# A change to a kernel

A Trainium2 kernel in raw Bass. Each change is traced through the code before it is run; then its result is given, and at the end why.

## The inputs

The reference program's inputs, by name, type and shape:

~~~text
L0_attn_a_inputs_q: float32 [8, 512, 256]
L0_attn_a_Wq: float32 [256, 256]
L0_attn_a_bq: float32 [256]
L0_attn_a_Wk: float32 [256, 256]
L0_attn_a_bk: float32 [256]
L0_attn_a_Wv: float32 [256, 256]
L0_attn_a_bv: float32 [256]
L0_attn_a_Wo: float32 [256, 256]
L0_attn_a_bo: float32 [256]
L0_attn_b_in_proj_w: float32 [1024, 256]
L0_attn_b_conv_w: float32 [512, 512, 4]
L0_attn_b_conv_b: float32 [512]
L0_attn_b_dt_w: float32 [512, 512]
L0_attn_b_dt_b: float32 [512]
L0_attn_b_A_log: float32 [512, 16]
L0_attn_b_D: float32 [512]
L0_attn_b_B_w: float32 [16, 512]
L0_attn_b_C_w: float32 [16, 512]
L0_attn_b_out_w: float32 [256, 512]
L0_ffn_Wr: float32 [256, 8]
L0_ffn_br: float32 [8]
L0_ffn_W1: float32 [8, 256, 512]
L0_ffn_b1: float32 [8, 512]
L0_ffn_W2: float32 [8, 512, 256]
L0_ffn_b2: float32 [8, 256]
~~~

## The kernel

This version passes the check below. Parts that the changes do not touch are left out, as marked.

~~~python
from contextlib import ExitStack
import concourse.bass as bass
from concourse import mybir
P = 128
BATCH, SEQ, D = 8, 512, 256
TOK = BATCH * SEQ
NCH = TOK // P
CPB = SEQ // P
KD = D // P
HEAD = 16
HPT = P // HEAD
E, HID = 8, 512
KH = HID // P
DI, NS, TAPS = 512, 16, 4
KI = DI // P
TILES = NCH + E - 1
TURNS = TILES // 2
XB = 8
XT = XB // 2
PAD = TAPS - 1
# ... lines 21 to 23 left out
I32 = mybir.dt.int32
U32 = mybir.dt.uint32
ALU = mybir.AluOpType
ACT = mybir.ActivationFunctionType
AX = mybir.AxisListType
ds = bass.DynSlice
RC, RA, AHEAD = 2, 5, 3
SLOTS = NS * KI
PAIRS, PE_PAIRS = NS // 2, 3
# ... lines 33 to 54 left out
CLIP_AT = (36, 44, 50, 56)
WT_AT = (39, 46, 52, 58)
BTC_AT = 41
GATE_AT = (45, 51, 57, 60)
# ... lines 59 to 73 stand in the diff
        def S(name):
            if name not in sems:
                sems[name] = ctx.enter_context(nc.semaphore(name))
# ... lines 77 to 85 stand in the diff
        ident = cst[:, C_ID:C_ID + P]
        tri, ones = cst[:, C_TRI:C_TRI + P], cst[:, C_ONE:C_ONE + P]
        blk = cst[:, C_BLK:C_BLK + P]
        heads = cst[:, C_BLK:C_BLK + P].rearrange("p (h m) -> p h m", h=HPT)[:, :, 0]
        tapw = sb("tapw", [P, TAPS, KD, DI])
        zw = sb("zw", [P, KD, DI])
        dtw = sb("dtw", [P, KI, DI])
        bcw = sb("bcw", [P, KI, 2 * NS])
        outw = sb("outw", [P, KI, D])
        a_neg = sb("a_neg", [P, KI, NS])
        mvec = sb("mvec", [P, 3, KI])
        far = sb("far", [P, KI * NS])
        far_sum = sb("far_sum", [P, 1])
        far_flag = sb("far_flag", [P, 1], I32)
        m_bt = [sb(f"m_bt{i}", [P, CPB, NS]) for i in range(2)]
# ... lines 101 to 109 stand in the diff
                self.at = at
            def take(self, n):
                v = arena[:, self.at:self.at + n]
                self.at += n
                assert self.at <= AR, self.at
                return v
        fs = Space(0)
        w1 = fs.take(E * KD * HID).rearrange("p (e k h) -> p e k h", e=E, k=KD)
        w2 = fs.take(E * KH * D).rearrange("p (e k d) -> p e k d", e=E, k=KH)
        b2 = fs.take(E * D).rearrange("p (e d) -> p e d", e=E)
        FEED = fs.at
        s = Space(FEED)
# ... lines 122 to 127 left out
        a_xt = s.take(KD * SEQ).rearrange("p (k t) -> p k t", k=KD)
        a_eq = s.take(KD * SEQ).rearrange("p (k t) -> p k t", k=KD)
        a_rq = s.take(KD * SEQ).rearrange("p (k t) -> p k t", k=KD)
        a_qf = s.take(KD * SEQ).rearrange("p (k t) -> p k t", k=KD)
        a_k = s.take(CPB * D).rearrange("p (c d) -> p c d", c=CPB)
        a_ek = s.take(CPB * D).rearrange("p (c d) -> p c d", c=CPB)
        a_v = s.take(CPB * KD * (P + 1)).rearrange("p (c k n) -> p c k n", c=CPB, k=KD)
        a_kv = s.take(KD * (P + HPT)).rearrange("p (k n) -> p k n", k=KD)
# ... lines 136 to 161 stand in the diff
        m_u = [u.rearrange("p (k t) -> p k t", k=KI) for u in u_raw]
        m_xn = [u[:, 0:CPB * D].rearrange("p (c d) -> p c d", c=CPB) for u in u_raw]
        m_dt = [s.take(KI * SEQ).rearrange("p (k t) -> p k t", k=KI) for _ in range(2)]
        m_sz = s.take(KI * SEQ).rearrange("p (k t) -> p k t", k=KI)
        m_xt = [s.take(KD * (SEQ + PAD)).rearrange("p (k t) -> p k t", k=KD) for _ in range(2)]
        m_wt = [s.take(CPB * DI).rearrange("p (c d) -> p c d", c=CPB) for _ in range(2)]
        m_dbt = [s.take(CPB * DI).rearrange("p (c d) -> p c d", c=CPB) for _ in range(2)]
        m_a = [s.take(SEQ) for _ in range(RA)]
        m_he = [s.take(KI * SEQ).rearrange("p (k t) -> p k t", k=KI) for _ in range(3)]
        m_ho = [s.take(KI * SEQ).rearrange("p (k t) -> p k t", k=KI) for _ in range(2)]
# ... lines 172 to 178 stand in the diff
        def row(c):
            return ds(c, 1) if not isinstance(c, int) else slice(c, c + 1)
        def load_ffn(eng, r):
            for e in range(E):
                eng.dma_start(w1[:, e], T["W1"][e].rearrange("(k p) h -> p k h", p=P)).then_inc(S(f"ld_ffn{r}"), 16)
                eng.dma_start(w2[:, e], T["W2"][e].rearrange("(k p) d -> p k d", p=P)).then_inc(S(f"ld_ffn{r}"), 16)
            eng.dma_start(b2, T["b2"].partition_broadcast(P)).then_inc(S(f"ld_ffn{r}"), 16)
        LD_FFN = 16 * (2 * E + 1)
        @block.sync
        def _(sp):
            xin = T["x"].rearrange("b (c p) d -> p b c d", p=P)
            for b in range(BATCH):
                if b == 1:
                    sp.dma_start(cst[:, :], T["cst"]).then_inc(S("ld_cst"), 16)
# ... lines 193 to 226 stand in the diff
                sp.dma_start(x[:, b * CPB:(b + 1) * CPB, :],
                             x_mid[b * SEQ:(b + 1) * SEQ].rearrange("(c p) d -> p c d", p=P))\
                    .then_inc(S(f"ld_mid{min(b, 1)}"), 16)
            for b in range(BATCH):
                sp.wait_ge(S("m_bchi"), b + 1)
                sp.dma_start(c_rows[b % 2], m_bc[NS:2 * NS, :]).then_inc(S("m_cst"), 16)
                sp.wait_ge(S("m_cst"), 16 * (b + 1))
                for n in range(NS):
# ... lines 235 to 261 stand in the diff
                g.tensor_tensor(xv, xv, bo.unsqueeze(1).to_broadcast([P, CPB, D]), ALU.add).then_inc(S("a_bias"), 1)
            g.wait_ge(S("ld_a"), 16 * 7)
# ... lines 264 to 284 stand in the diff
                g.memset(xt[:, :, 0:PAD], 0.0).then_inc(S("m_zero"), 1)
            def c_product(i):
                h = m_ho[i // 2 % 2] if i % 2 else m_he[i // 2 % 3]
                g.wait_ge(S("m_scan"), KI * (i + 1))
                g.wait_ge(S(f"m_cl{i % RC}"), 16 * (i // RC + 1))
                g.tensor_tensor(h, h, m_c[i % RC].unsqueeze(1).to_broadcast([P, KI, SEQ]), ALU.mult)\
                    .then_inc(S("m_cp"), 1)
            for pair in range(BATCH * NS // 2):
                c_product(2 * pair)
# ... lines 294 to 300 stand in the diff
            a.dma_start(wqkv[:, :, 0:D], T["Wq"].rearrange("(k p) n -> p k n", p=P)).then_inc(S("ld_a"), 16)
            a.dma_start(wqkv[:, :, D:2 * D], T["Wk"].rearrange("(k p) n -> p k n", p=P)).then_inc(S("ld_a"), 16)
            a.dma_start(wqkv[:, :, 2 * D:3 * D], T["Wv"].rearrange("(k p) n -> p k n", p=P)).then_inc(S("ld_a"), 16)
            a.dma_start(wo, T["Wo"].rearrange("(k p) n -> p k n", p=P)).then_inc(S("ld_a"), 16)
            a.dma_start(bkv, T["bkv"].partition_broadcast(P)).then_inc(S("ld_a"), 16)
            a.dma_start(bo, T["bo"].partition_broadcast(P)).then_inc(S("ld_a"), 16)
            a.dma_start(bq, T["bq"]).then_inc(S("ld_a"), 16)
            a.dma_start(wr[:, :, :], T["Wr"].rearrange("(k p) e -> p k e", p=P)).then_inc(S("ld_r"), 16)
            a.dma_start(br[:, :], T["br"].partition_broadcast(P)).then_inc(S("ld_r"), 16)
            a.dma_start(b1t[:, :, :], T["b1"]).then_inc(S("ld_r"), 16)
            a.wait_ge(S("ld_x1"), 16 * (BATCH - 1))
            for dst, name in ((zw, "zw"), (dtw, "dtw"), (bcw, "bcw"), (outw, "outw")):
                a.dma_start(dst[:, :, :], T[name].rearrange("(k p) n -> p k n", p=P)).then_inc(S("ld_m"), 16)
            a.dma_start(a_neg[:, :, :], T["A_log"]).then_inc(S("ld_m"), 16)
            a.dma_start(mvec[:, :, :], T["mvec"]).then_inc(S("ld_m"), 16)
            def xt_copy(b):
                a.wait_ge(S("a_tr"), b + 1)
                if not (isinstance(b, int) and b == 0):
                    a.wait_ge(S("a_kvp"), CPB * b)
                for k in range(KD):
                    last = a.activation(a_xt[:, k, :], ps[k][:, :], ACT.Copy)
                last.then_inc(S("a_xt"), 1)
            def attention(b, before, more):
                a.wait_ge(S("a_q"), b + 1)
                if not (isinstance(b, int) and b == 0):
# ... lines 326 to 330 left out
                if before:
                    o_copy(b - 1)
                a.wait_ge(S("a_kb"), CPB * b + CPB)
                if not (isinstance(b, int) and b == 0):
# ... lines 335 to 338 left out
            def o_copy(b):
                a.wait_ge(S("a_otr"), b + 1)
                if not (isinstance(b, int) and b == 0):
                    a.wait_ge(S("a_ymm"), b)
                for k in range(KD):
                    last = a.activation(a_ot[:, k, :], ps[2 + k][:, :], ACT.Copy)
                last.then_inc(S("a_ot"), 1)
            a.wait_ge(S("ld_a"), 16 * 7)
            xt_copy(0)
            attention(0, False, True)
            with a.Fori(1, BATCH - 1) as b:
# ... lines 350 to 355 stand in the diff
                    if b >= 2:
                        a.wait_ge(S("f_lgmm"), BATCH * r + b - 1)
                    for k in range(KD):
                        last = a.activation(f_xt[b % 2][:, k, :], ps[2 * (b % 2) + k][:, :], ACT.Copy)
                    last.then_inc(S("f_xt"), 1)
# ... lines 361 to 371 stand in the diff
                    a.activation(a_neg[:, :, :], a_neg[:, :, :], ACT.Copy, scale=-1.0).then_inc(S("m_aexp"), 1)
                    a.activation(mvec[:, 1, :], mvec[:, 1, :], ACT.Copy, scale=0.5).then_inc(S("m_aexp"), 1)
                def xt(par, n):
                    a.wait_ge(S(f"f{r}_tr{par}"), n + 1)
                    a.wait_ge(S(f"f{r}_h{par}"), n)
                    a.activation(t_xt[par], ps[par][:, 0:KD * P].rearrange("p (k t) -> p k t", k=KD), ACT.Copy)\
# ... lines 378 to 385 left out
                def expert(j):
                    return a.value_load(tile_e[0:1, ds(j, 1)] if not isinstance(j, int) else tile_e[0:1, j:j + 1],
                                        min_val=0, max_val=E - 1)
                H = TILES // 2
                a.wait_ge(S("f_pos"), r + 1)
                xt(0, 0)
                xt(1, 0)
                def turn(i, more):
                    relu(expert(2 * i), 0, i)
                    xt(0, i + 1)
                    relu(expert(2 * i + 1), 1, i)
                    if more:
                        xt(1, i + 1)
                turn(0, True)
                with a.Fori(1, H - 1) as i:
                    turn(i, True)
# ... lines 402 to 407 stand in the diff
                    if n >= 2:
                        a.wait_ge(S("m_y0"), KI * (n - 1))
                i = CPB * n + c
                a.activation(m_xn[n % 2][:, c, :], x[:, i, :], ACT.Identity, bias=nw[2][:, i:i + 1],
                             scale=rstd[:, i:i + 1]).then_inc(S("m_xn"), 1)
            def m_xtcopy(n, k):
                a.wait_ge(S("m_xtr"), KD * n + k + 1)
                a.activation(m_xt[n % 2][:, k, PAD:], ps[XT_BANK[k]][:, :], ACT.Copy).then_inc(S("m_xtc"), 1)
# ... lines 416 to 419 left out
            def m_bchi(n):
# ... lines 421 to 423 left out
                a.activation(m_bc[0:2 * NS, :], ps[BC_BANK][0:2 * NS, :], ACT.Copy).then_inc(S("m_bchi"), 1)
            def m_utevac(n, o):
                a.wait_ge(S("m_utr"), KI * n + o + 1)
                a.activation(m_wt[n % 2][:, :, o * P:(o + 1) * P],
                             ps[UT_BANK[o]][:, :].rearrange("p (c d) -> p c d", c=CPB), ACT.Copy)\
                    .then_inc(S("m_utc"), 1)
            def m_thevac(n, o):
# ... lines 431 to 434 left out
                a.activation(dt, dt, ACT.Copy, bias=0.5, scale=0.5).then_inc(S("m_dt0"), 1)
# ... lines 436 to 448 left out
            def m_input(i, c):
                b, n = i // NS, i % NS
# ... lines 451 to 455 left out
                a.activation(m_dbt[i % 2][:, c, :], m_wt[b % 2][:, c, :], ACT.Copy, bias=1e-6,
# ... lines 457 to 496 left out
        def _(v):
            chain = S("v_chain")
            count = [0]
            def link(ins):
                count[0] += 1
                ins.then_inc(chain, 1)
                v.wait_ge(chain, count[0])
# ... lines 504 to 536 left out
            def a_kvbias(b):
                if not (isinstance(b, int) and b == 0):
                    v.wait_ge(S("a_kvmm"), b)
                for c in range(CPB):
# ... lines 541 to 543 left out
                    v.tensor_tensor(a_k[:, c, :], ps[4 + c % 2][:, 0:D], bkv[:, 0:D], ALU.add).then_inc(S("a_kb"), 1)
# ... lines 545 to 550 left out
            def a_normalise(b):
# ... lines 552 to 563 left out
                for bank, u0, n in AT_BANKS:
                    g = ps[bank][:, 0:n * (P + HPT)].rearrange("p (u n) -> p u n", u=n)
                    last = v.tensor_tensor(o[:, u0:u0 + n], g[:, :, 0:P].rearrange("p u (h m) -> p u h m", h=HPT),
                                           a_nr[:, u0 * HPT:(u0 + n) * HPT].rearrange("p (u h) -> p u h", u=n)
                                           .unsqueeze(3).to_broadcast([P, n, HPT, HEAD]), ALU.mult)
                last.then_inc(S("a_o"), 1)
            def a_qfeature(b):
                v.wait_ge(S("a_eq"), b + 1)
                if not (isinstance(b, int) and b == 0):
                    v.wait_ge(S("a_at"), b)
                v.scalar_tensor_tensor(out=a_qf, in0=a_eq, scalar=1.0, in1=a_rq, op0=ALU.min, op1=ALU.add)\
                    .then_inc(S("a_qf"), 1)
            def a_mask(b):
                v.wait_ge(S("a_kvmm"), b + 1)
                for k in range(KD):
                    g = ps[4][:, k * (P + 1):(k + 1) * (P + 1)]
                    v.tensor_tensor(a_kv[:, k, 0:P], g[:, 0:P], blk, ALU.mult)
                    last = v.tensor_scalar(a_kv[:, k, P:P + HPT], heads, g[:, P:P + 1], None, ALU.mult)
                last.then_inc(S("a_mask"), 1)
            def a_update(b):
                v.wait_ge(S("a_ymm"), b + 1)
                v.wait_ge(S("a_bias"), b + 1)
                for h in range(2):
                    c = CPB * b + 2 * h
                    xv = x[:, ds(c, 2) if not isinstance(b, int) else slice(c, c + 2), :]
                    last = v.tensor_tensor(xv, ps[6 + h][:, :].rearrange("p (c d) -> p c d", c=2), xv, ALU.add)
# ... lines 590 to 593 left out
                last.then_inc(S("a_xupd"), 1)
            def attention(b, before, more):
                if more:
                    a_norm(b + 1)
                if before:
# ... lines 599 to 602 left out
                if before:
# ... lines 604 to 608 left out
            v.wait_ge(S("ld_x1"), 16 * (BATCH - 1))
            first_stats(CPB, NCH)
            v.wait_ge(S("ld_a"), 16 * 7)
            v.wait_ge(S("ld_cst"), 16)
            v.wait_ge(S("a_vone"), 1)
            attention(0, False, True)
            with v.Fori(1, BATCH - 1) as b:
                attention(b, True, True)
# ... lines 617 to 623 stand in the diff
                for b in range(BATCH):
                    if b >= 2:
                        v.wait_ge(S("f_tr"), BATCH * r + b - 1)
                    for c in range(CPB):
                        last = ln_apply(f_xn[b % 2][:, c, :], CPB * b + c)
                    last.then_inc(S("f_xn"), 1)
# ... lines 630 to 635 left out
                v_log = ps[7][:, 0:NCH * E].rearrange(ce, e=E)
                link(v.tensor_tensor(lg, v_log, br[:, :].unsqueeze(1).to_broadcast([P, NCH, E]), ALU.add))
                link(v.tensor_reduce(r_mx, lg, AX.X, ALU.max))
                top = r_mx.unsqueeze(2).to_broadcast([P, NCH, E])
                link(v.tensor_tensor(eq, lg, top, ALU.is_equal))
                v.tensor_tensor(lg, lg, top, ALU.subtract).then_inc(S("f_lg"), 1)
                link(v.tensor_tensor(eq, eq, cst[:, C_DESC:C_DESC + E].unsqueeze(1).to_broadcast([P, NCH, E]), ALU.mult))
                link(v.tensor_reduce(r_m2, eq, AX.X, ALU.max))
                v.tensor_tensor(oh, eq, r_m2.unsqueeze(2).to_broadcast([P, NCH, E]), ALU.is_equal)\
                    .then_inc(S("f_oh"), 1)
                v.wait_ge(S("f_ex"), r + 1)
                link(v.tensor_reduce(r_se, ex, AX.X, ALU.add))
                link(v.reciprocal(r_mx, r_se))
                link(v.tensor_copy(pmax, r_mx))
                v.wait_ge(S("f_rank"), r + 1)
                link(v.tensor_copy(tot, ps[6][:, 0:NCH * E].rearrange("p (c e) -> p e c", e=E)))
                link(v.tensor_tensor_scan(out=r_cum, data0=cst[:, C_RST:C_RST + E * NCH], data1=r_tot, initial=0.0,
                                          op0=ALU.mult, op1=ALU.add))
                link(v.tensor_tensor(r_cmp.rearrange(ec, e=E), cum[:, :, NCH - 1:NCH].to_broadcast([P, E, NCH]),
                                     cst[:, C_THR:C_THR + NCH].unsqueeze(1).to_broadcast([P, E, NCH]), ALU.is_gt))
                link(v.tensor_reduce(r_tl, r_cmp.rearrange(ec, e=E), AX.X, ALU.add))
                link(v.tensor_tensor_scan(out=r_te, data0=ones[:, 0:E], data1=r_tl, initial=0.0,
                                          op0=ALU.mult, op1=ALU.add))
                v.tensor_tensor(r_ba, r_te, r_tl, ALU.subtract)
                link(v.tensor_tensor(cum, cum, tot, ALU.subtract))
                link(v.tensor_scalar(r_ba, r_ba, float(P), -1.0, ALU.mult, ALU.add))
                link(v.tensor_tensor(cum, cum, r_ba.unsqueeze(2).to_broadcast([P, E, NCH]), ALU.add))
                link(v.tensor_tensor(pm, ps[5][:, 0:NCH * E].rearrange(ce, e=E), r_cum.rearrange("p (e c) -> p c e", e=E),
# ... lines 664 to 687 stand in the diff
                    e = v.value_load(tile_e[0:1, ds(j, 1)] if not isinstance(j, int) else tile_e[0:1, j:j + 1],
                                     min_val=0, max_val=E - 1)
                    v.wait_ge(S(f"f{r}_ymm{par}"), k + 1)
                    if not (isinstance(k, int) and k == 0):
# ... lines 692 to 727 stand in the diff
                first_stats(lo, hi)
                v.scalar_tensor_tensor(out=nw[2][:, lo:hi], in0=mean[:, lo:hi], scalar=-1.0, in1=rstd[:, lo:hi],
                                       op0=ALU.mult, op1=ALU.mult).then_inc(S("m_stat0"), 1)
            m_stats(0, CPB)
            v.wait_ge(S("m_aexp"), 3)
            link(v.tensor_scalar(far[:, :], a_neg[:, :, :].rearrange("p k s -> p (k s)"), -5.0, None, ALU.is_lt))
            v.tensor_reduce(far_sum[:, :], far[:, :], AX.X, ALU.add).then_inc(S("m_far"), 1)
            v.wait_ge(S("m_farsum"), 1)
            link(v.tensor_copy(far_flag[:, :], ps[7][:, 0:1]))
# ... lines 737 to 739 left out
            def m_btcopy(n):
                v.wait_ge(S("m_btr"), n + 1)
                v.tensor_copy(m_bt[n % 2][:, :, :], ps[BT_BANK][:, :].rearrange("p (c j) -> p c j", c=CPB)[:, :, 0:NS])\
                    .then_inc(S("m_btc"), 1)
            def m_weigh(n, o):
# ... lines 745 to 747 left out
                v.tensor_tensor(w, ps[DTT_BANK[o]][:, :].rearrange("p (c d) -> p c d", c=CPB), w, ALU.mult)\
                    .then_inc(S("m_wt"), 1)
            def m_gate(b, o):
                v.wait_ge(S("m_zth"), KI * b + o + 1)
                v.scalar_tensor_tensor(out=m_sz[:, o, :], in0=m_sz[:, o, :], scalar=1.0,
                                       in1=ps[Z_BANK[o]][:, :], op0=ALU.add, op1=ALU.mult).then_inc(S("m_sz"), 1)
            def m_skip(b, k):
                v.wait_ge(S("m_nsum"), KI * (PE_PAIRS * (b + 1) - 1) + k + 1)
                v.scalar_tensor_tensor(out=ps[4 + k][:, :], in0=m_u[b % 2][:, k, :], scalar=mvec[:, 2, k:k + 1],
                                       in1=ps[4 + k][:, :], op0=ALU.mult, op1=ALU.add).then_inc(S("m_y0"), 1)
            def m_add(pair, k):
# ... lines 759 to 765 left out
                v.tensor_tensor(ps[4 + k][:, :], ps[4 + k][:, :], m_he[pair % 3][:, k, :], ALU.add)\
                    .then_inc(S("m_add"), 1)
            def m_final(b, k):
                v.wait_ge(S("m_add"), KI * ((PAIRS - PE_PAIRS) * (b + 1) - 1) + k + 1)
                v.wait_ge(S("m_sz"), KI * b + k + 1)
                v.scalar_tensor_tensor(out=m_sz[:, k, :], in0=ps[4 + k][:, :], scalar=0.5, in1=m_sz[:, k, :],
                                       op0=ALU.mult, op1=ALU.mult).then_inc(S("m_y"), 1)
            def m_update(b, h, bank):
# ... lines 774 to 776 left out
                v.tensor_tensor(xv, ps[bank][:, :].rearrange("p (c d) -> p c d", c=2), xv, ALU.add)\
                    .then_inc(S("m_xupd"), 1)
                if h == 0:
                    return
                v.wait_ge(S("m_xupd"), 2 * b + 2)
# ... lines 782 to 791 left out
            def m_scan(g, clip):
# ... lines 793 to 807 left out
                v.tensor_tensor_scan(out=h[:, k, :], data0=m_a[g % RA], data1=ps[2 + g % 2][:, :],
                                     initial=0.0, op0=ALU.mult, op1=ALU.add).then_inc(S("m_scan"), 1)
# ... lines 810 to 844 left out
        def _(t):
# ... lines 846 to 870 left out
            def a_attend(b):
                t.wait_ge(S("a_qf"), b + 1)
                t.wait_ge(S("a_mask"), b + 1)
                if not (isinstance(b, int) and b == 0):
                    t.wait_ge(S("a_xadd"), b)
                for bank, u0, n in AT_BANKS:
                    for u in range(u0, u0 + n):
                        c, k = u // KD, u % KD
                        at = (u - u0) * (P + HPT)
                        last = t.matmul(ps[bank][:, at:at + P + HPT], a_qf[:, k, c * P:(c + 1) * P], a_kv[:, k, :],
# ... lines 881 to 903 left out
            def attention(b, before, more):
                a_query(b)
                if before:
                    a_attend(b - 1)
                a_keyvalue(b)
                if before:
# ... lines 910 to 914 left out
            t.wait_ge(S("ld_cst"), 16)
# ... lines 916 to 919 left out
            with t.Fori(1, BATCH - 1) as b:
                attention(b, True, True)
            attention(BATCH - 1, True, False)
# ... lines 923 to 928 stand in the diff
                    t.wait_ge(S("a_xupd"), BATCH)
                else:
                    t.wait_ge(S("m_stat"), BATCH)
                for b in range(BATCH):
                    t.wait_ge(S("f_xn"), BATCH * r + b + 1)
                    if b >= 2:
                        t.wait_ge(S("f_xt"), BATCH * r + b - 1)
                    for k in range(KD):
                        for c in range(CPB):
                            last = turned(ps[2 * (b % 2) + k][:, c * P:(c + 1) * P], f_xn[b % 2][:, c, :], k, c)
# ... lines 939 to 941 left out
                logits(r, BATCH - 1)
                t.wait_ge(S("f_oh"), r + 1)
                t.matmul(ps[5][:, 0:NCH * E], tri, r_oh, start=True, stop=True)
# ... lines 945 to 961 stand in the diff
                        t.wait_ge(S(f"f{r}_xt{par}"), n)
                    for k in range(KD):
                        last = turned(ps[par][:, k * P:(k + 1) * P], t_n[par], k, 0)
                    last.then_inc(S(f"f{r}_tr{par}"), 1)
                def expert(j):
                    return t.value_load(tile_e[0:1, ds(j, 1)] if not isinstance(j, int) else tile_e[0:1, j:j + 1],
# ... lines 968 to 983 left out
                def second(j, par, n):
                    e = expert(j)
                    t.wait_ge(S(f"f{r}_relu{par}"), n + 1)
                    t.wait_ge(S(f"f{r}_y{par}"), n)
# ... lines 988 to 992 left out
                H = TILES // 2
                t.wait_ge(S(f"ld_ffn{r}"), LD_FFN)
                t.wait_ge(S("f_pos"), r + 1)
# ... lines 996 to 998 left out
                def turn(i, more):
                    turn_hidden(0, i)
                    first(2 * i + 1, 1, i)
                    tr(0, i + 1)
                    second(2 * i, 0, i)
                    turn_hidden(1, i)
                    first(2 * i + 2, 0, i + 1)
                    if more:
                        tr(1, i + 1)
                    second(2 * i + 1, 1, i)
                turn(0, True)
                with t.Fori(1, H - 1) as i:
                    turn(i, True)
                turn(H - 1, False)
                turn_hidden(0, H)
                second(TILES - 1, 0, H)
            def logits(r, b):
                t.wait_ge(S("f_xt"), BATCH * r + b + 1)
                for c in range(CPB):
                    j = (CPB * b + c) * E
                    for k in range(KD):
                        last = t.matmul(ps[7][:, j:j + E], f_xt[b % 2][:, k, c * P:(c + 1) * P], wr[:, k, :],
# ... lines 1021 to 1026 stand in the diff
                    if n:
                        t.wait_ge(S("m_wt"), KI * n)
                elif n >= 2:
                    t.wait_ge(S("m_sz"), KI * (n - 1))
# ... lines 1031 to 1033 left out
            def m_conv(n, o, i):
                if o == 0 and i == 0:
                    t.wait_ge(S("m_xtc"), KD * n + 1)
                if o == 0 and i == TAPS:
# ... lines 1038 to 1040 left out
                d, k = i // TAPS, i % TAPS
                mm = t.matmul(ps[CONV_BANK[o]][:, :], tapw[:, k, d, o * P:(o + 1) * P], m_xt[n % 2][:, d, k:k + SEQ],
                              start=(i == 0), stop=(i == TAPS * KD - 1))
                if i == TAPS * KD - 1:
# ... lines 1045 to 1050 left out
            def m_bcmm(n, k):
                if k == 0:
                    t.wait_ge(S("m_utc"), KI * (n + 1))
                mm = t.matmul(ps[BC_BANK][0:2 * NS, :], bcw[:, k, :], m_u[n % 2][:, k, :], start=(k == 0), stop=(k == KI - 1))
                if k == KI - 1:
                    mm.then_inc(S("m_bcmm"), 1)
            def m_dtmm(n, o, k):
                if k == 0:
                    if o == 0 and n >= 2:
                        t.wait_ge(S("m_xupd"), 2 * (n - 2) + 1)
# ... lines 1061 to 1074 left out
            def m_bturn(n):
                t.wait_ge(S("m_bchi"), n + 1)
                if n >= 2:
                    t.wait_ge(S("m_xupd"), 2 * (n - 1))
                for c in range(CPB):
                    last = t.transpose(ps[BT_BANK][:, c * P:c * P + 2 * NS], m_bc[0:2 * NS, c * P:(c + 1) * P],
                                       ident[0:2 * NS, 0:2 * NS])
# ... lines 1082 to 1087 left out
            def m_zmm(b, o, k):
                end = b == BATCH - 1
                if k == 0:
                    if o == 0:
                        t.wait_ge(S("m_xupd" if end else "m_btc"), 2 * b if end else b + 2)
                    if o == 1:
                        t.wait_ge(S("m_xupd" if end else "m_wt"), 2 * b - 1 if end else KI * (b + 1) + 2)
# ... lines 1095 to 1136 left out
            def m_prep(n, q):
                for o in range(KI):
                    for i in range(TAPS * KD):
# ... lines 1140 to 1186 left out
def kernel(**inputs):
    import numpy as np
# ... lines 1189 to 1191 left out
    def a(name):
        return np.asarray(inputs[name])
    def cols(v):
        return v.reshape(-1, P).T
    cst = np.zeros((P, C_ALL), np.float32)
    i = np.arange(P)
    cst[:, C_ID:C_ID + P] = i[:, None] == i
    cst[:, C_TRI:C_TRI + P] = i[:, None] <= i
    cst[:, C_ONE:C_ONE + P] = 1
    cst[:, C_BLK:C_BLK + P] = i[:, None] // HEAD == i // HEAD
# ... lines 1202 to 1209 stand in the diff
        "x": a("L0_attn_a_inputs_q"),
        "Wq": a("L0_attn_a_Wq"), "Wk": a("L0_attn_a_Wk"), "Wv": a("L0_attn_a_Wv"), "Wo": a("L0_attn_a_Wo"),
        "bq": cols(a("L0_attn_a_bq")),
        "bkv": np.concatenate([a("L0_attn_a_bk"), a("L0_attn_a_bv")]),
# ... lines 1214 to 1217 left out
        "ip_x": a(B + "in_proj_w")[0:DI],
        "zw": a(B + "in_proj_w")[DI:2 * DI].T,
        "conv": a(B + "conv_w").transpose(2, 1, 0),
        "dtw": a(B + "dt_w").T,
        "bcw": np.concatenate([a(B + "B_w"), a(B + "C_w")]).T,
        "outw": a(B + "out_w").T,
        "A_log": a(B + "A_log").reshape(KI, P, NS).transpose(1, 0, 2),
        "mvec": np.stack([cols(a(B + "conv_b")), cols(a(B + "dt_b")), cols(a(B + "D"))], 1),
    }
    nc = bacc.Bacc("TRN2", target_bir_lowering=False, num_devices=1)
    T, feed = {}, {}
    for name, v in arrays.items():
        v = np.ascontiguousarray(v)
        feed[f"in_{name}"] = v
        T[name] = nc.dram_tensor(f"in_{name}", v.shape, mb.dt.from_np(v.dtype), kind="ExternalInput").ap()
    T["out"] = nc.dram_tensor("out_x", (BATCH, SEQ, D), mb.dt.float32, kind="ExternalOutput").ap()
    build(nc, T)
    r = run(nc, [feed], core_ids=[0])
    return r.results[0]["out_x"]
~~~

## The check

Each version is built for the chip and then run in the instruction-level simulator with its race detector on. The run must end, and the outputs must be finite and agree with the reference within bounds. A version can fail by a data race, a semaphore race, a deadlock, NaN or inf, wrong values, a read of memory that it has not written, or a refusal by the build. The simulator fills memory that was never written with NaN and refuses most reads of bytes that still belong to an earlier tile.

## Change 1, to the kernel above

~~~diff
--- before.py
+++ after.py
@@ -59,15 +59,17 @@
 XT_BANK, CONV_BANK, UT_BANK, OUT_BANK = (0, 1), (0, 1, 0, 1), (0, 1, 0, 1), (0, 1)
 BC_BANK, BT_BANK, DT_BANK, DTT_BANK, Z_BANK = 1, 1, (0, 0, 1, 0), (0, 0, 1, 0), (1, 0, 1, 1)
 AT_BANKS = ((6, 0, 3), (7, 3, 3), (1, 6, 2))
+V_TOK, V_PMAX, V_MEAN, V_RSTD, NV = 0, 1, 2, 3, 4
+COLS = 40
+GROUP = 8
 C_ID, C_TRI, C_ONE, C_BLK = 0, P, 2 * P, 3 * P
 C_RST = 4 * P
 C_THR = C_RST + E * NCH
 C_DESC = C_THR + NCH
 C_IOTA = C_DESC + E
-C_TOK = C_IOTA + 40
-C_ALL = C_TOK + NCH
-X_MEAN, X_RSTD, X_PMAX, X_TOK = D, D + 1, D + 2, D + 3
-XW = D + 4
+C_TOK = C_IOTA + COLS
+C_LANE = C_TOK + NCH
+C_ALL = C_LANE + P
 def build(nc, T):
     with ExitStack() as ctx:
         sems = {}
@@ -77,9 +79,9 @@
             return sems[name]
         def sb(name, shape, dt=F32):
             return ctx.enter_context(nc.sbuf_tensor(name, shape, dt))
-        x_all = sb("x", [P, NCH, XW])
-        x = x_all[:, :, 0:D]
-        mean, rstd, pmax = [x_all[:, :, i] for i in (X_MEAN, X_RSTD, X_PMAX)]
+        x = sb("x", [P, NCH, D])
+        vals = sb("vals", [P, NCH, NV])
+        mean, rstd, pmax = [vals[:, :, i] for i in (V_MEAN, V_RSTD, V_PMAX)]
         cst = sb("cst", [P, C_ALL])
         stats = sb("stats", [P, NCH, 6])
         nw = [sb(f"nw{i}", [P, NCH]) for i in range(4)]
@@ -101,9 +103,8 @@
         wr = sb("wr", [P, KD, E])
         br = sb("br", [P, E])
         b1t = sb("b1t", [P, E, KH])
-        pos = sb("pos", [P, NCH], U32)
-        tile_e = sb("tile_e", [P, 40], I32)
-        AR = 34900
+        tile_e = sb("tile_e", [P, COLS], I32)
+        AR = 34850
         arena = sb("arena", [P, AR])
         class Space:
             def __init__(self, at):
@@ -136,26 +137,33 @@
         a_nr = s.take(CPB * KD * HPT)
         a_o = s.take(CPB * D).rearrange("p (c d) -> p c d", c=CPB)
         a_ot = s.take(KD * SEQ).rearrange("p (k t) -> p k t", k=KD)
-        pad = s.take(XW)
+        zero_row = s.take(D)
         s = Space(FEED)
         f_xn = [s.take(CPB * D).rearrange("p (c d) -> p c d", c=CPB) for _ in range(2)]
         tail = s.at
         f_xt = [s.take(KD * SEQ).rearrange("p (k t) -> p k t", k=KD) for _ in range(2)]
+        router = s.at
         r_lg, r_eq, r_ex, r_oh, r_pm, r_tot, r_cum, r_cmp = [s.take(NCH * E) for _ in range(8)]
         r_mx, r_se, r_m2, r_pf = [s.take(NCH) for _ in range(4)]
         r_tl, r_te, r_ba = [s.take(E) for _ in range(3)]
-        assert s.at <= AR - KI * (DI + D)
+        r_cmp2, r_te40, r_hi, r_ge, r_col = s.take(COLS * E), s.take(COLS), s.take(NCH), s.take(NCH * COLS), s.take(COLS)
+        tabs = s.take(NV * COLS).rearrange("p (v j) -> p v j", v=NV)
+        idx = s.take(COLS).bitcast(U32)
+        r_h = s.take(GROUP * COLS).rearrange("p (c j) -> p c j", c=GROUP)
+        r_val = [s.take(GROUP * NV * COLS).rearrange("p (c v j) -> p c v j", c=GROUP, v=NV) for _ in range(2)]
+        assert s.at <= AR - 2 * KI * DI - KI * D, s.at
+        r_lo = [q.rearrange("p c d -> p (c d)").rearrange("p (c l) -> p c l", c=GROUP) for q in f_xn]
         s = Space(tail)
-        r_cmp2, r_te40 = s.take(40 * E), s.take(40)
-        s = Space(tail)
-        t_x = [s.take(XW) for _ in range(XB)]
+        t_x = [s.take(D) for _ in range(XB)]
         t_n = [s.take(D) for _ in range(2)]
         t_xt = [s.take(KD * P).rearrange("p (k t) -> p k t", k=KD) for _ in range(2)]
+        assert s.at <= router + 4 * NCH * E, s.at
+        s = Space(AR - 2 * KI * DI - KI * D - 5 * HID)
         t_h = [s.take(HID) for _ in range(2)]
         t_ht = [s.take(HID).rearrange("p (k t) -> p k t", k=KH) for _ in range(2)]
         t_y = [s.take(D) for _ in range(2)]
-        s = Space(AR - KI * (DI + D))
-        cw = s.take(KI * DI).rearrange("p (k n) -> p k n", k=KI)
+        s = Space(AR - 2 * KI * DI - KI * D)
+        cw = [s.take(KI * DI).rearrange("p (k n) -> p k n", k=KI) for _ in range(2)]
         ipw = s.take(KI * D).rearrange("p (k n) -> p k n", k=KI)
         s = Space(0)
         u_raw = [s.take(KI * SEQ) for _ in range(2)]
@@ -172,7 +180,7 @@
         m_c = [s.take(SEQ) for _ in range(RC)]
         m_bc = s.take(SEQ)
         ps = [ctx.enter_context(nc.psum_tensor(f"ps{i}", [P, 512], F32)) for i in range(8)]
-        xs = [nc.dram_tensor(f"sorted_rows{r}", (TILES * P, XW), F32, kind="Internal").ap() for r in range(2)]
+        xs = [nc.dram_tensor(f"rows{r}", (TOK + 1, D), F32, kind="Internal").ap() for r in range(2)]
         c_rows = [nc.dram_tensor(f"c_rows{i}", (NS, SEQ), F32, kind="Internal").ap() for i in range(2)]
         x_mid = nc.dram_tensor("residual", (TOK, D), F32, kind="Internal").ap()
         block = ctx.enter_context(nc.Block())
@@ -193,34 +201,17 @@
                 sp.dma_start(x[:, b * CPB:(b + 1) * CPB, :], xin[:, b]).then_inc(S(f"ld_x{min(b, 1)}"), 16)
             sp.wait_ge(S("ld_x1"), 16 * (BATCH - 1))
             load_ffn(sp, 0)
-            sp.wait_ge(S("a_xupd"), BATCH)
-            sp.wait_ge(S("xs_padded"), 32)
+            def store_rows(r, b):
+                sp.dma_start(xs[r][b * SEQ:(b + 1) * SEQ].rearrange("(c p) d -> p c d", p=P),
+                             x[:, b * CPB:(b + 1) * CPB, :]).then_inc(S(f"f{r}_rows"), 16)
+            for b in range(BATCH):
+                sp.wait_ge(S("a_xupd"), b + 1)
+                store_rows(0, b)
             sp.dma_start(ipw, T["ip_x"].rearrange("(k p) d -> p k d", p=P)).then_inc(S("ld_ipw"), 16)
             for k in range(TAPS):
-                if k:
-                    sp.wait_ge(S("tap_mm"), KD * k)
-                sp.dma_start(cw, T["conv"][k].rearrange("(k p) d -> p k d", p=P)).then_inc(S(f"ld_cw{k}"), 16)
-            def tiles_loop(r):
-                def at(j):
-                    return xs[r][j * P:(j + 1) * P] if isinstance(j, int) else xs[r][ds(j * P, P)]
-                def load(k, kmod, par):
-                    if not (isinstance(k, int) and k < XT):
-                        sp.wait_ge(S(f"f{r}_st{par}"), 16 * (k - XT + 1))
-                    sp.dma_start(t_x[2 * kmod + par], at(2 * k + par)).then_inc(S(f"f_x{2 * kmod + par}"), 16)
-                sp.wait_ge(S("f_scat"), 16 * NCH * (r + 1))
-                for k in range(XT):
-                    load(k, k, 0)
-                    load(k, k, 1)
-                whole = TURNS // XT
-                with sp.Fori(1, whole) as i:
-                    for m in range(XT):
-                        load(XT * i + m, m, 0)
-                        load(XT * i + m, m, 1)
-                for k in range(XT * whole, TURNS + 1):
-                    load(k, k % XT, 0)
-                    if k < TURNS:
-                        load(k, k % XT, 1)
-            tiles_loop(0)
+                if k >= 2:
+                    sp.wait_ge(S("tap_mm"), KD * (k - 1))
+                sp.dma_start(cw[k % 2], T["conv"][k].rearrange("(k p) d -> p k d", p=P)).then_inc(S(f"ld_cw{k}"), 16)
             sp.wait_ge(S("f0_st0"), 16 * (TURNS + 1))
             sp.wait_ge(S("f0_st1"), 16 * TURNS)
             for b in range(BATCH):
@@ -235,27 +226,24 @@
                     i = NS * b + n
                     if i >= RC:
                         sp.wait_ge(S("m_cp"), i - RC + 1)
+                    if n == NS - 4 and b:
+                        sp.wait_ge(S("m_xupd"), 2 * b)
+                        store_rows(1, b - 1)
                     sp.dma_start(m_c[i % RC], c_rows[b % 2][n].partition_broadcast(P)).then_inc(S(f"m_cl{i % RC}"), 16)
             sp.wait_ge(S("m_xupd"), 2 * BATCH)
+            store_rows(1, BATCH - 1)
             load_ffn(sp, 1)
-            tiles_loop(1)
             sp.wait_ge(S("f1_st0"), 16 * (TURNS + 1))
             sp.wait_ge(S("f1_st1"), 16 * TURNS)
         @block.gpsimd
         def _(g):
             g.memset(a_v[:, :, :, P:P + 1], 1.0).then_inc(S("a_vone"), 1)
-            g.memset(pad, 0.0).then_inc(S("zero"), 1)
+            g.memset(zero_row, 0.0).then_inc(S("zero"), 1)
+            g.wait_ge(S("ld_cst"), 16)
+            g.tensor_copy(vals[:, :, V_TOK], cst[:, C_TOK:C_TOK + NCH]).then_inc(S("tok"), 1)
             g.wait_ge(S("zero"), 1)
-            g.wait_ge(S("ld_cst"), 16)
-            g.tensor_copy(x_all[:, :, X_TOK:X_TOK + 1].bitcast(U32), cst[:, C_TOK:C_TOK + NCH].unsqueeze(2))\
-                .then_inc(S("tok"), 1)
-            g.tensor_scalar(pad[:, X_TOK:X_TOK + 1].bitcast(U32), pad[:, X_TOK:X_TOK + 1], float(TOK), None, ALU.add)\
-                .then_inc(S("tok"), 1)
-            g.wait_ge(S("tok"), 2)
-            g.wait_ge(S("ld_x1"), 16 * (BATCH - 1))
             for r in range(2):
-                g.dma_start(xs[r].rearrange("(n p) d -> p n d", p=P), pad.unsqueeze(1).to_broadcast([P, TILES, XW]))\
-                    .then_inc(S("xs_padded"), 16)
+                g.dma_start(xs[r][TOK:TOK + 1], zero_row[0:1, :]).then_inc(S("row_zeroed"), 16)
             def a_bias(b):
                 g.wait_ge(S("a_xn"), b + 1)
                 xv = x[:, ds(CPB * b, CPB) if not isinstance(b, int) else slice(CPB * b, CPB * b + CPB), :]
@@ -264,21 +252,25 @@
             a_bias(0)
             with g.Fori(1, BATCH) as b:
                 a_bias(b)
-            def scatter(r):
-                g.wait_ge(S("f_pos"), r + 1)
-                g.wait_ge(S("xs_padded"), 32)
-                for c in range(NCH):
-                    g.indirect_dma_start(out=xs[r], out_offset=bass.IndirectOffsetOnAxis(ap=pos[:, c:c + 1], axis=0),
-                                         in_=x_all[:, c, :], in_offset=None).then_inc(S("f_scat"), 16)
+            def gather(r, j):
+                g.indirect_dma_start(out=t_x[j % XB], out_offset=None, in_=xs[r],
+                                     in_offset=bass.IndirectOffsetOnAxis(ap=idx[:, j:j + 1], axis=0))\
+                    .then_inc(S(f"f_x{j % XB}"), 16)
             def send_tiles(r):
+                g.wait_ge(S(f"f{r}_rows"), 16 * BATCH)
+                g.wait_ge(S("row_zeroed"), 32)
+                g.wait_ge(S("f_idx"), r + 1)
+                for j in range(XB):
+                    gather(r, j)
                 for j in range(TILES):
                     k, par = j // 2, j % 2
                     g.wait_ge(S(f"f{r}_y{par}"), k + 1)
-                    place = bass.IndirectOffsetOnAxis(ap=t_x[j % XB][:, X_TOK:X_TOK + 1].bitcast(U32), axis=0)
                     g.indirect_dma_start(out=x_mid if r == 0 else T["out"].rearrange("b s d -> (b s) d"),
-                                         out_offset=place, in_=t_y[par], in_offset=None, bounds_check=TOK - 1,
+                                         out_offset=bass.IndirectOffsetOnAxis(ap=idx[:, j:j + 1], axis=0),
+                                         in_=t_y[par], in_offset=None, bounds_check=TOK - 1,
                                          oob_is_err=False).then_inc(S(f"f{r}_st{par}"), 16)
-            scatter(0)
+                    if j + XB < TILES:
+                        gather(r, j + XB)
             send_tiles(0)
             g.wait_ge(S("m_stat0"), 1)
             for xt in m_xt:
@@ -294,7 +286,6 @@
                 c_product(2 * pair + 1)
                 g.wait_ge(S("m_cp"), 2 * pair + 2)
                 g.tensor_tensor(m_he[pair % 3], m_he[pair % 3], m_ho[pair % 2], ALU.add).then_inc(S("m_q"), 1)
-            scatter(1)
             send_tiles(1)
         @block.scalar
         def _(a):
@@ -350,6 +341,11 @@
                 attention(b, True, True)
             attention(BATCH - 1, True, False)
             o_copy(BATCH - 1)
+            def tap_copy(k):
+                for d in range(KD):
+                    n = KD * k + d
+                    a.wait_ge(S("tap_mm"), n + 1)
+                    a.activation(tapw[:, k, d, :], ps[n % 2][:, :], ACT.Copy).then_inc(S("tapw"), 1)
             def feed(r):
                 for b in range(BATCH):
                     a.wait_ge(S("f_tr"), BATCH * r + b + 1)
@@ -361,11 +357,8 @@
                 a.wait_ge(S("f_lg"), r + 1)
                 a.activation(r_ex, r_lg, ACT.Exp).then_inc(S("f_ex"), 1)
                 if r == 0:
-                    for k in range(TAPS):
-                        for d in range(KD):
-                            n = KD * k + d
-                            a.wait_ge(S("tap_mm"), n + 1)
-                            a.activation(tapw[:, k, d, :], ps[n % 2][:, :], ACT.Copy).then_inc(S("tapw"), 1)
+                    for k in range(TAPS // 2):
+                        tap_copy(k)
                     a.wait_ge(S("ld_m"), 16 * 6)
                     a.activation(a_neg[:, :, :], a_neg[:, :, :], ACT.Exp).then_inc(S("m_aexp"), 1)
                     a.wait_ge(S("m_aexp"), 1)
@@ -402,6 +395,8 @@
                 turn(H - 1, False)
                 relu(expert(TILES - 1), 0, H)
             feed(0)
+            for k in range(TAPS // 2, TAPS):
+                tap_copy(k)
             def m_norm(n, c):
                 if c == 0:
                     a.wait_ge(S("m_stat0"), min(n, 1) + 1)
@@ -617,7 +612,6 @@
             attention(BATCH - 1, True, False)
             a_normalise(BATCH - 1)
             a_update(BATCH - 1)
-            v.wait_ge(S("xs_padded"), 32)
             def feed(r, updated, n_updated):
                 v.wait_ge(S(updated), n_updated)
                 layer_norm_scales()
@@ -664,24 +658,46 @@
                                      ALU.add))
                 link(v.tensor_tensor(pm, pm, oh, ALU.mult))
                 link(v.tensor_reduce(r_pf, pm, AX.X, ALU.add))
-                v.tensor_copy(pos[:, :], r_pf)
+                iota = cst[:, C_IOTA:C_IOTA + COLS]
+                ge = r_ge.rearrange("p (c j) -> p c j", j=COLS)
+                link(v.tensor_scalar(r_col, iota, float(P), None, ALU.mult))
+                link(v.tensor_tensor(ge, r_pf.unsqueeze(2).to_broadcast([P, NCH, COLS]),
+                                     r_col.unsqueeze(1).to_broadcast([P, NCH, COLS]), ALU.is_ge))
+                link(v.tensor_reduce(r_hi, ge, AX.X, ALU.add))
+                link(v.tensor_scalar(r_hi, r_hi, -1.0, None, ALU.add))
+                link(v.scalar_tensor_tensor(out=r_pf, in0=r_hi, scalar=-float(P), in1=r_pf, op0=ALU.mult, op1=ALU.add))
+                v.wait_ge(S("tok"), 1)
+                for i in range(NCH // GROUP):
+                    cs = slice(GROUP * i, GROUP * (i + 1))
+                    if i >= 2:
+                        v.wait_ge(S("f_inv"), NCH // GROUP * r + i - 1)
+                    v.tensor_tensor(r_lo[i % 2], cst[:, C_LANE:C_LANE + P].unsqueeze(1).to_broadcast([P, GROUP, P]),
+                                    r_pf[:, cs].unsqueeze(2).to_broadcast([P, GROUP, P]), ALU.is_equal)
+                    link(v.tensor_tensor(r_h, iota.unsqueeze(1).to_broadcast([P, GROUP, COLS]),
+                                         r_hi[:, cs].unsqueeze(2).to_broadcast([P, GROUP, COLS]), ALU.is_equal))
+                    v.tensor_tensor(r_val[i % 2], r_h.unsqueeze(2).to_broadcast([P, GROUP, NV, COLS]),
+                                    vals[:, cs, :].unsqueeze(3).to_broadcast([P, GROUP, NV, COLS]), ALU.mult)\
+                        .then_inc(S("f_hot"), 1)
                 c2 = r_cmp2.rearrange("p (j e) -> p j e", e=E)
-                link(v.tensor_tensor(c2, cst[:, C_IOTA:C_IOTA + 40].unsqueeze(2).to_broadcast([P, 40, E]),
-                                     r_te.unsqueeze(1).to_broadcast([P, 40, E]), ALU.is_ge))
+                link(v.tensor_tensor(c2, iota.unsqueeze(2).to_broadcast([P, COLS, E]),
+                                     r_te.unsqueeze(1).to_broadcast([P, COLS, E]), ALU.is_ge))
                 link(v.tensor_reduce(r_te40, c2, AX.X, ALU.add))
                 v.tensor_scalar(tile_e[:, :], r_te40, float(E - 1), None, ALU.min).then_inc(S("f_pos"), 1)
+                v.wait_ge(S("f_inv"), NCH // GROUP * (r + 1))
+                link(v.tensor_scalar(r_col, ps[4][:, 0:COLS], float(TOK), None, ALU.add))
+                v.tensor_copy(idx, r_col).then_inc(S("f_idx"), 1)
+                link(v.tensor_copy(tabs, ps[4][:, 0:NV * COLS].rearrange("p (v j) -> p v j", v=NV)))
                 def hid(par, n):
                     v.wait_ge(S(f"f{r}_h{par}"), n + 1)
                     v.wait_ge(S(f"f{r}_ht{par}"), n)
                     v.tensor_copy(t_h[par], ps[2 + par][:, :]).then_inc(S(f"f{r}_hc{par}"), 1)
-                def norm(k, n, kmod, par):
-                    q = 2 * kmod + par
-                    tx = t_x[q]
-                    before = r * ((TILES - q + XB - 1) // XB)
-                    v.wait_ge(S(f"f_x{q}"), 16 * (n + before + 1))
-                    if not (isinstance(k, int) and k == 0):
+                def norm(k, par):
+                    j = 2 * k + par
+                    uses = r * ((TILES - j % XB + XB - 1) // XB) + j // XB + 1
+                    v.wait_ge(S(f"f_x{j % XB}"), 16 * uses)
+                    if k:
                         v.wait_ge(S(f"f{r}_tr{par}"), k)
-                    v.tensor_scalar(t_n[par], tx[:, 0:D], tx[:, X_MEAN:X_MEAN + 1], tx[:, X_RSTD:X_RSTD + 1],
+                    v.tensor_scalar(t_n[par], t_x[j % XB], tabs[:, V_MEAN, j:j + 1], tabs[:, V_RSTD, j:j + 1],
                                     ALU.subtract, ALU.mult).then_inc(S(f"f{r}_n{par}"), 1)
                 def bias(k, par):
                     j = 2 * k + par
@@ -692,36 +708,27 @@
                         v.wait_ge(S(f"f{r}_st{par}"), 16 * k)
                     v.tensor_tensor(t_y[par], ps[6 + par][:, 0:D], b2[:, row(e), :].rearrange("p a d -> p (a d)"), ALU.add)\
                         .then_inc(S(f"f{r}_yb{par}"), 1)
-                def result(k, kmod, par):
-                    tx = t_x[2 * kmod + par]
+                def result(k, par):
+                    j = 2 * k + par
                     v.wait_ge(S(f"f{r}_yb{par}"), k + 1)
-                    v.scalar_tensor_tensor(out=t_y[par], in0=t_y[par], scalar=tx[:, X_PMAX:X_PMAX + 1], in1=tx[:, 0:D],
-                                           op0=ALU.mult, op1=ALU.add).then_inc(S(f"f{r}_y{par}"), 1)
+                    v.scalar_tensor_tensor(out=t_y[par], in0=t_y[par], scalar=tabs[:, V_PMAX, j:j + 1],
+                                           in1=t_x[j % XB], op0=ALU.mult, op1=ALU.add).then_inc(S(f"f{r}_y{par}"), 1)
                 v.wait_ge(S(f"ld_ffn{r}"), LD_FFN)
-                v.wait_ge(S("f_pos"), r + 1)
-                norm(0, 0, 0, 0)
-                norm(0, 0, 0, 1)
+                norm(0, 0)
+                norm(0, 1)
                 hid(0, 0)
-                def turn(k, n, kmod):
-                    norm(k + 1, n, (kmod + 1) % XT, 0)
+                for k in range(TURNS):
+                    norm(k + 1, 0)
                     hid(1, k)
                     bias(k, 0)
-                    if not (isinstance(k, int) and k == TURNS - 1):
-                        norm(k + 1, n, (kmod + 1) % XT, 1)
-                    result(k, kmod, 0)
+                    if k < TURNS - 1:
+                        norm(k + 1, 1)
+                    result(k, 0)
                     hid(0, k + 1)
                     bias(k, 1)
-                    result(k, kmod, 1)
-                for k in range(XT - 1):
-                    turn(k, 0, k)
-                whole = (TURNS - XT) // XT
-                with v.Fori(1, whole + 1) as i:
-                    for m in range(XT):
-                        turn(XT * i - 1 + m, i, (XT - 1 + m) % XT)
-                for k in range(XT * whole + XT - 1, TURNS):
-                    turn(k, (k + 1) // XT, k % XT)
+                    result(k, 1)
                 bias(TURNS, 0)
-                result(TURNS, TURNS % XT, 0)
+                result(TURNS, 0)
             feed(0, "a_xupd", BATCH)
             v.wait_ge(S("ld_mid0"), 16)
             def m_stats(lo, hi):
@@ -923,6 +930,16 @@
             a_attend(BATCH - 1)
             a_oturn(BATCH - 1, BATCH - 1)
             a_out(BATCH - 1)
+            def tap(k):
+                t.wait_ge(S(f"ld_cw{k}"), 16)
+                for d in range(KD):
+                    n = KD * k + d
+                    if n >= 2:
+                        t.wait_ge(S("tapw"), n - 1)
+                    for c in range(KI):
+                        last = t.matmul(ps[n % 2][:, :], ipw[:, c, d * P:(d + 1) * P], cw[k % 2][:, c, :],
+                                        start=(c == 0), stop=(c == KI - 1))
+                    last.then_inc(S("tap_mm"), 1)
             def feed(r):
                 t.wait_ge(S("ld_r"), 16 * 3)
                 if r == 0:
@@ -945,17 +962,17 @@
                 t.matmul(ps[6][:, 0:NCH * E], ones, r_oh, start=True, stop=True).then_inc(S("f_rank"), 1)
                 if r == 0:
                     t.wait_ge(S("ld_ipw"), 16)
-                    for k in range(TAPS):
-                        t.wait_ge(S(f"ld_cw{k}"), 16)
-                        for d in range(KD):
-                            n = KD * k + d
-                            if n >= 2:
-                                t.wait_ge(S("tapw"), n - 1)
-                            for c in range(KI):
-                                last = t.matmul(ps[n % 2][:, :], ipw[:, c, d * P:(d + 1) * P], cw[:, c, :],
-                                                start=(c == 0), stop=(c == KI - 1))
-                            last.then_inc(S("tap_mm"), 1)
-                    t.wait_ge(S("tapw"), TAPS * KD)
+                    for k in range(TAPS // 2):
+                        tap(k)
+                for i in range(NCH // GROUP):
+                    t.wait_ge(S("f_hot"), NCH // GROUP * r + i + 1)
+                    for c in range(GROUP):
+                        last = t.matmul(ps[4][:, 0:NV * COLS], r_lo[i % 2][:, c, :],
+                                        r_val[i % 2][:, c].rearrange("p v j -> p (v j)"),
+                                        start=(i == 0 and c == 0), stop=(i == NCH // GROUP - 1 and c == GROUP - 1))
+                    last.then_inc(S("f_inv"), 1)
+                if r == 0:
+                    t.wait_ge(S("tapw"), KD * TAPS // 2)
                 def tr(par, n):
                     t.wait_ge(S(f"f{r}_n{par}"), n + 1)
                     if not (isinstance(n, int) and n == 0):
@@ -1021,6 +1038,9 @@
                                         start=(k == 0), stop=(k == KD - 1))
                 last.then_inc(S("f_lgmm"), 1)
             feed(0)
+            for k in range(TAPS // 2, TAPS):
+                tap(k)
+            t.wait_ge(S("tapw"), TAPS * KD)
             def m_turn(n, k):
                 if k == 0:
                     t.wait_ge(S("m_xn"), CPB * (n + 1))
@@ -1202,8 +1222,9 @@
     cst[:, C_RST:C_RST + E * NCH] = np.arange(E * NCH) % NCH != 0
     cst[:, C_THR:C_THR + NCH] = np.arange(NCH) * P
     cst[:, C_DESC:C_DESC + E] = E - np.arange(E)
-    cst[:, C_IOTA:C_IOTA + 40] = np.arange(40)
-    cst[:, C_TOK:C_TOK + NCH] = np.arange(NCH) * P + i[:, None]
+    cst[:, C_IOTA:C_IOTA + COLS] = np.arange(COLS)
+    cst[:, C_LANE:C_LANE + P] = i
+    cst[:, C_TOK:C_TOK + NCH] = np.arange(NCH) * P + i[:, None] - TOK
     B = "L0_attn_b_"
     arrays = {
         "cst": cst,
~~~

### Trace

1. The diff, in order.
- Constants: `C_TOK`, new `C_LANE`, `C_ALL`.
- SBUF: `x_all` splits into `x` and `vals`; `pos` goes; `AR` is 34850.
- Arena: `zero_row` for `pad`; new router buffers; `t_*` moved; `cw` doubled.
- DRAM: `xs` becomes TOK+1 rows.
- SP: `store_rows` on `f{r}_rows`; wait on `xs_padded` and the tile loads removed.
- GpSimd: `zero_row`, `row_zeroed`, gathers replace scatters.
- ScalarE and TensorE: taps 2 and 3 move after `feed(0)`; matmuls into `ps[4]` on `f_hot`/`f_inv`.
- VectorE: wait on `xs_padded` removed; one-hots, `idx`, `tabs`, static loop.
- Host: lane constants, token minus TOK.

2. SBUF total in bytes. Arena 139400, x 32768, vals 512, cst (512+256+32+8+40+32+128 = 1008 words) 4032, stats 768, nw 512, tapw 16384, zw 4096, dtw 8192, bcw 512, outw 4096, a_neg 256, mvec 48, far 256, two flags 8, m_bt 512, wr 64, br 32, b1t 128, tile_e 160. The sum is 212736. The Trainium skill's SBUF page gives about 208 KiB usable, 212992. It fits narrowly; padding the three odd small tensors to 32 bytes adds 64.

3. Arena. FEED = 8192+8192+2048 = 18432; tail = 20480; router = 22528. Eight buffers of 256 reach 24576, then 24704 and 24728, then cmp2 25048, te40 25088, hi 25120, ge 26400, col 26440, tabs 26600, idx 26640, r_h 26960, r_val 29520. The assert's limit is 34850-4096-1024 = 29730: holds. `t_x` ends at 22528, `t_n` 23040, `t_xt` 23552, equal to router+1024: holds. `t_h`..`t_y` fill 27170..29730, over `r_val` but not `tabs` or `idx`. `cw` is 29730..33826 and `ipw` 33826..34850. The last Mamba buffer `m_bc` ends at 34828.

4. Do the tile buffers overwrite live router data? `t_x` covers `f_xt`; the gathers wait `f_idx`, which follows the logits. `t_n` and `t_xt` cover r_lg, r_eq, r_ex, r_oh, all consumed before VectorE reaches `norm`. `t_h` covers `r_val`; VectorE waits `f_inv` 4(r+1) before `hid`. Closed.

5. One-hots. For i = 0,1 no wait; i = 2 waits `f_inv` 4r+1, and i = 3 waits 4r+2, so each half of `r_lo`/`r_val` has been read. TensorE waits `f_hot` 4r+i+1. `ps[4][:, 0:160]` gets 32 matmuls, start on the first and stop on the last, in one bank. Each slot has at most one hit, so an empty slot sums to 0 and `idx` = 4096, the zero row; a used one gives its token. Gather rows reach 4096 of 4097; the scatter's bound of 4095 drops 4096. `ps[4]` is read before `tabs`, hence before `norm`, transposes and any later bank use that follows from them. Closed.

6. Gathers. j = 0..7 start after `f{r}_rows` 128, `row_zeroed` 32 and `f_idx`. Gather 8 reuses `t_x[0]` after `f0_y0` 1, which VectorE raises from `result(0,0)`, the last reader. The last is j = 38, slot 6. `norm` waits 16*(j//8+1), plus uses in round 0: slots 0..6 five, slot 7 four; (39-q+7)//8 gives 5 for q = 6 and 4 for q = 7. Each DMA on a slot is issued after the previous one was consumed. Closed.

7. Taps. cw[0] is rewritten for k = 2 after `tap_mm` 2, both matmul groups of tap 0; k = 3 after 4. TensorE waits `tapw` 4 before the tiles use banks 0 and 1, and `tapw` 8 before Mamba. ScalarE copies taps 2,3 after `feed(0)`, in the same order. Closed.

8. `store_rows(1, b-1)` waits `m_xupd` 2b at n = 12 of batch b. Could SP stall the C rows that this update needs? The interleaving that places `m_update` is left out, so this stays open. The round-0 stores wait `a_xupd` b+1, which follows the last write of each slice; reloading x follows `f0_st*`, which follow `f0_rows`. That part closes.

9. `zero_row`: who writes and reads these bytes? GpSimd memsets it and waits `zero`, then `g.dma_start(xs[r][TOK:TOK + 1], zero_row[0:1, :])` twice on `row_zeroed`. It lies after all the attention buffers in the arena: printed takes are 4*1024, 2*1024, 1032, 272, 64, 2*1024 = 9560, so its start is at least 18432+9560 = 27992. With wqkv 1536, wo 512, bkv 512, bo 256, bq 2 and one a_xn of 1024 (their lines left out) it would be 31834..32090, inside `cw[1]` = 31778..33826. Even without that guess, any place from 27992 up lies in bytes rewritten after attention: `r_val`/`t_h`/`t_y`, `cw` or `ipw`.

10. Is the DMA read of `zero_row` finished before that rewrite? The removed SP line `sp.wait_ge(S("xs_padded"), 32)` stood before the ipw and cw loads, and VectorE's `v.wait_ge(S("xs_padded"), 32)` before `feed(0)`. Now the only wait on `row_zeroed` is GpSimd's in `send_tiles`, after `f{r}_rows`. The name is new, so left-out lines do not wait on it.

11. Does another chain close it? SP reaches the cw[1] load after `a_xupd` 8. VectorE's `a_update` waits `a_bias`, and GpSimd raises `a_bias` after issuing the two DMAs. That orders the issue only. The Trainium skill's DMA page says the ordering an author has is the completion semaphore, and that nothing orders DMAs across engines or queues. The load of `cw[1]` from SP waits nothing tied to `row_zeroed`; taps 0 and 1 are issued before GpSimd's wait could matter. If the bytes fell under `r_val`, VectorE would likewise lack that wait. So a DMA read and a later write of the same SBUF bytes are unordered.

12. In time, the read is a short transfer issued at the start, so the values would most likely be right; the fault is the missing ordering, which a race detector working from semaphores meets at the SP load, before the FFN tiles. Steps 2 to 7 found no earlier failure; step 8 is only an open possibility. The forecast is a data race on the arena bytes of `zero_row`, with some chance that the detector does not hold the early DMA read open.

Verdict before the run: it fails with a data race (chance of passing: 27 in 100).

### Result

The version failed with a data race.

~~~text
RaceCondition: Single-core race (core 0)
WRITE(arena) without proper synchronization with prior op READ(arena) that updates row_zeroed to 32, but this WRITE only waited on row_zeroed >= 0. Both are SDMA packets (numbered per (queue, engine) ring, over the whole run, in the order their producers registered them): prior is packets on SWDGE queue 0 (qPoolDynamic) engines 0,1,2,3,4,5,6,7,8,9,10,11,12,13,14,15 (#1 on engine 0); current is packets on HWDGE queue of SP (qSPDynamicHW) engines 0,1,2,3,4,5,6,7,8,9,10,11,12,13,14,15 (#36 on engine 0): different DMA queues, and nothing but a waited semaphore orders packets across queues. Remedy: [cut]
Prior Instruction I-433 :  PL DMACopy out=[dt.float32@rows1_set+1048576:[[16, 16], [1, 1], [1, 16]]] in=[dt.float32@arena_set+31834:[[34850, 1], [16, 16], [1, 16]]] queue=qPoolDynamic mode=Copy oob_is_err=True cce_op=AluOpType.bypass single_packet=False ant_dge_precooked=False  update:S[row_zeroed]+=16
Current Instruction I-97 :  SP DMACopy out=[dt.float32@arena_set+31778:[[34850, 128], [512, 4], [1, 512]]] in=[dt.float32@in_conv_set+262144:[[512, 128], [65536, 4], [1, 512]]] queue=qSPDynamicHW mode=Copy oob_is_err=True cce_op=AluOpType.bypass single_packet=False ant_dge_precooked=True  update:S[ld_cw1]+=16
~~~

## Trying a fix

Steps 9 to 11 found it: I-433 is the GpSimd read of `zero_row` at 31834, and I-97 the SP load of `cw[1]` at 31778, which waits on `row_zeroed` for nothing instead of 32. The remedy text is cut. SP needs that wait; `r_val` ends at 29520, so VectorE does not.

~~~diff
--- before.py
+++ after.py
@@ -208,4 +208,5 @@
                 sp.wait_ge(S("a_xupd"), b + 1)
                 store_rows(0, b)
+            sp.wait_ge(S("row_zeroed"), 32)
             sp.dma_start(ipw, T["ip_x"].rearrange("(k p) d -> p k d", p=P)).then_inc(S("ld_ipw"), 16)
             for k in range(TAPS):
~~~

Both zero-row DMAs together raise `row_zeroed` to 32, so the wait orders their reads before every tap load. GpSimd issues them after `zero` and `ld_cst`, which need nothing from this point of SP, so no cycle arises and no space changes. Later buffers over these bytes follow waits downstream of it. The remaining risk is a hidden fault: the interleaving around `store_rows(1, b - 1)`, or the late taps. `m_bturn` already waits for the same `m_xupd` count, so a deadlock looks unlikely. Chance of passing: 80 in 100.

The patched version failed with a data race.

~~~text
RaceCondition: Single-core race (core 0)
WRITE(arena) without proper synchronization with prior op READ(arena) which is DVE instruction #410, but this WRITE is only synchronized with DVE instructions through #409.
Prior Instruction I-5429 : DVE TensorTensor wait:S[v_chain]>=78 out=[dt.float32@arena_set+26960:[[34850, 128], [1, 1280]]] in=[dt.float32@arena_set+26640:[[34850, 128], [40, 8], [0, 4], [1, 40]], dt.float32@vals_set:[[128, 128], [1, 32], [0, 40]]] op=AluOpType.mult  update:S[f_hot]++1
Current Instruction I-5431 : DVE TensorTensor out=[dt.float32@arena_set+26640:[[34850, 128], [1, 320]]] in=[dt.float32@cst_set+808:[[1008, 128], [0, 8], [1, 40]], dt.float32@arena_set+25096:[[34850, 128], [1, 8], [0, 40]]] op=AluOpType.is_equal  update:S[v_chain]++1
Prior Instruction Traceback:
  File
~~~

### A second try, on top of the first

The first fault is gone, and a second that it hid now shows, inside VectorE. I-5429 is the `r_val` multiply of group 0: it reads the one `r_h` at 26640 and raises only `f_hot`. I-5431 is group 1's `is_equal` into the same `r_h`; its `r_hi` input at 25096 is 25088 plus 8. Between them stands only the `r_lo` compare, and VectorE has synchronised through #409, not #410. `link` covers writing `r_h`, not reading it. For groups 2 and 3 the `f_inv` wait reaches only group i - 2. The added line without `link` set it off. A repair can make VectorE wait for the previous multiply before it rewrites `r_h`; its own `f_hot` already counts that, at 4r + i. The other printed unlinked steps here are followed by a linked one before their inputs are rewritten.

~~~diff
--- before.py
+++ after.py
@@ -671,4 +671,6 @@
                 for i in range(NCH // GROUP):
                     cs = slice(GROUP * i, GROUP * (i + 1))
+                    if i:
+                        v.wait_ge(S("f_hot"), NCH // GROUP * r + i)
                     if i >= 2:
                         v.wait_ge(S("f_inv"), NCH // GROUP * r + i - 1)
~~~

Before group i, rounds and groups so far have raised `f_hot` exactly 4r + i times, all by VectorE itself, so the wait is met and orders each read of `r_h` before its rewrite. It cannot deadlock and takes no space. Group 0 of round 1 is covered by the many links since. A later hidden fault is the main risk: the gathers, the late taps, or the stores during the scans, none of which a run has reached yet. The trace closes the first two. Chance of passing: 77 in 100.

The patched version passed the check.

The run confirms that the two waits together satisfy the check; it was not made on a chip. Both are real orderings, so the patch cures the two faults and keeps the whole change. The `f_hot` wait could stand just before the `r_h` line instead, since the `r_lo` compare does not touch `r_h`. The `row_zeroed` wait also holds `ipw`, and could stand before the `cw[1]` load.

## Why change 1 failed

Two rules decide the case. The first message gives one: only a waited semaphore orders packets across queues. The Trainium skill's DMA page agrees, and adds that the full increment is what shows a transfer to be finished. Before the change, `sp.wait_ge(S("xs_padded"), 32)` ahead of the `ipw` load did this work for the padding source. `a_bias`, which `a_update` waits for, follows only the issue of the stores.

The second fault is a rewrite of a buffer that an earlier instruction of the same engine still reads. The check counts such a read by a compute instruction as finished only when a wait of the engine reaches that instruction or a later compute instruction of the engine, directly or through another engine's semaphore, or after an explicit drain of the engine; program order is not enough. `r_h` is new in the change and had a single copy, so no older wait protected it, and the `link` on its write orders only what reads it afterwards.

On a chip the hazard is real, but by the code the output should survive (not run). Row 4096 feeds only padding slots. Their mean, rstd and pmax in `tabs` are zero, and `bounds_check=TOK - 1` drops their stores. A late read would fetch finite weights there.

The trace in hindsight. The forecast of a data race on the bytes of `zero_row` was right. Steps 9 to 11 decided it: the bytes, the missing wait, and issue taken apart from completion. The message prints 31834 and 31778, so step 9's sum over left-out lines, a guess at the time, is settled. The alternative that `r_val` might hold the bytes falls away, since it ends at 29520.

Step 5 is false where it closes the one-hots: it follows `r_lo` and `r_val` through their two halves, but never asks when the single `r_h` may be rewritten. The second run showed that fault, which the first had hidden.

Step 2 is false in a detail: "adds 64". Padding `mvec` from 48 to 64 bytes and the two 4-byte flags to 32 adds 16+28+28 = 72; the 212736 total stands and still fits.

Step 8's open doubt about stalled C rows rested on a left-out interleaving; the patched version keeps that store and passes, which settles it for the simulator only.

To carry over. When a change replaces a semaphore and removes the waits on the old one, check whether the new DMA's source bytes are rewritten later, by an engine or by a load on another queue, and whether that write is ordered after the DMA's completion, directly or through a chain of waits, not merely after its issue. In a new loop, ask the same of each single buffer: which wait stands between its last read and its next write, even on one engine?
